# A change to a kernel

A Trainium2 kernel in Tile for eight cores. Each change is traced through the code before it is run; then its result is given, and at the end why.

## The inputs

From the reference program:

~~~python
kernel_name = 'mk_adj_preln_d2_adj_128_77babb'
~~~

The reference program's inputs, by name, type and shape, before any split over the cores:

~~~text
x: bfloat16 [8, 2048, 128]
adj: bfloat16 [2048, 2048]
L0_gnn_Theta1: bfloat16 [640, 128]
L0_gnn_bias: bfloat16 [128]
L1_gnn_w: bfloat16 [128, 128]
L1_gnn_a_src: bfloat16 [128]
L1_gnn_a_dst: bfloat16 [128]
~~~

## The kernel

This version passes the check below.

~~~python
from concourse import mybir, bass, libnrt
A = mybir.AluOpType
AF = mybir.ActivationFunctionType
BF = mybir.dt.bfloat16
F32 = mybir.dt.float32
E = mybir.EngineType
NB = 16
EPS = 1e-5
SAFE = 13.0
def input_shard_spec():
    return {"x": (("core_a", "core_b", "hbm"), None, None)}
def route(arm, dst_rank):
    lg = arm.logical - arm.logical % 8 + dst_rank
    lg %= libnrt.TRN2_NUM_CORES_PER_NODE
    pd = libnrt.logical_to_physical_core_id(lg, arm.node_id_4, trn_type="TRN2")
    ps = arm.pa.phys
    pa = libnrt.PhysicalAddress.from_phys(pd)
    assert pd // 8 == ps // 8
    return pa, libnrt.get_dma_mask_from_physical(ps, pd)
def arrivals(arm, dst_rank):
    n = 0
    base = arm.logical - arm.logical % 8
    pd = libnrt.logical_to_physical_core_id((base + dst_rank) % 128, arm.node_id_4, trn_type="TRN2")
    for r in range(1, 8):
        ps = libnrt.logical_to_physical_core_id((base + r) % 128, arm.node_id_4, trn_type="TRN2")
        n += libnrt.get_dma_mask_from_physical(ps, pd).bit_count()
    return n
def kernel(tc, ins, outs):
    nc = tc.nc
    x, adj = ins["x"], ins["adj"]
    out = outs[0]
    pid = nc.partition_id()
    def rows(ap):
        return ap.rearrange("(c p t) f -> p c t f", c=4, t=4)
    groups = [list(range(8))]
    with tc.sbuf_pool(name="sb", bufs=1) as sb, tc.sbuf_pool(name="wk", bufs=3) as wk, \
            tc.psum_pool(name="pp", bufs=2) as pp:
        xs = sb.tile([128, NB, 128], BF, name="xs")
        adjs = sb.tile([128, NB, 2048], BF, name="adjs")
        a = [adjs[:, k, :] for k in range(NB)]
        a2 = [adjs[:, 2 * k:2 * k + 2, :].rearrange("p a b -> p (a b)") for k in range(NB // 2)]
        th = sb.tile([128, 5, 128], BF, name="th")
        wext = sb.tile([128, 129], BF, name="wext")
        bias = sb.tile([128, 128], BF, name="bias")
        zer = sb.tile([128, 512], BF, name="zer")
        nc.vector.memset(zer[:], 0.0)
        asd = sb.tile([128, 2, 128], BF, name="asd")
        for c in range(4):
            nc.sync.dma_start(out=xs[:, 4 * c:4 * c + 4, :], in_=rows(x[0])[:, c])
        av = rows(adj)
        for k in range(NB):
            if k < NB - 1:
                nc.sync.dma_start(out=a[k], in_=av[:, k // 4, k % 4])
            else:
                for q in range(4):
                    nc.sync.dma_start(out=a[k][:, 512 * q:512 * q + 512], in_=av[:, k // 4, k % 4, 512 * q:512 * q + 512])
            if k == 2:
                nc.sync.dma_start(out=bias[:], in_=ins["L0_gnn_bias"].rearrange("(a f) -> a f", a=1).to_broadcast([128, 128]))
                nc.sync.dma_start(out=th[:], in_=ins["L0_gnn_Theta1"].rearrange("(m f) o -> f m o", m=5))
        nc.sync.dma_start(out=wext[:, 0:128], in_=ins["L1_gnn_w"][:, :])
        nc.sync.dma_start(out=asd[:, 0, :], in_=ins["L1_gnn_a_src"].rearrange("(a f) -> a f", a=1).to_broadcast([128, 128]))
        nc.sync.dma_start(out=asd[:, 1, :], in_=ins["L1_gnn_a_dst"].rearrange("(a f) -> a f", a=1).to_broadcast([128, 128]))
        evt = sb.tile([128, 8, 512], BF, name="evt")
        idn = sb.tile([128, 128], BF, name="idn")
        nc.gpsimd.memset(idn[:], 0.0)
        nc.gpsimd.affine_select(out=idn[:], in_=idn[:], pattern=[[-1, 128]], compare_op=A.not_equal,
                                fill=1.0, base=0, channel_multiplier=1)
        mone = sb.tile([128, 1], F32, name="mone")
        nc.gpsimd.memset(mone[:], -1.0)
        epst = sb.tile([128, 1], F32, name="epst")
        nc.gpsimd.memset(epst[:], EPS)
        def layernorm(src, dst, nd):
            n = src.shape[1]
            st = wk.tile([128, 4, 6], F32, name="st")
            mv = wk.tile([128, 4, 2], F32, name="mv")
            for t in range(n):
                nc.vector.bn_stats(st[:, t, :], src[:, t, :])
                nc.vector.bn_aggr(mv[:, t, :], st[:, t, :])
            rs = wk.tile([128, 4], F32, name="rs")
            nc.scalar.activation(rs[:, 0:n], mv[:, 0:n, 1], AF.Ln, bias=epst[:])
            nc.scalar.activation(rs[:, 0:n], rs[:, 0:n], AF.Exp, scale=-0.5)
            if nd < n:
                nm = wk.tile([128, 4], F32, name="nm")
                nc.vector.scalar_tensor_tensor(nm[:, nd:n], mv[:, nd:n, 0], -1.0, rs[:, nd:n], A.mult, A.mult)
            if nd:
                tmp = wk.tile([128, 4, 128], BF, name="lnt", bufs=1)
                for t in range(nd):
                    nc.vector.tensor_scalar(tmp[:, t, :], src[:, t, :], mv[:, t, 0:1], rs[:, t:t + 1], A.subtract, A.mult)
                nc.vector.tensor_scalar(dst[:, 0:nd, :], tmp[:, 0:nd, :], 0.0, None, A.max)
            for t in range(nd, n):
                nc.scalar.activation(dst[:, t, :], src[:, t, :], AF.Relu, bias=nm[:, t:t + 1], scale=rs[:, t:t + 1])
        nc.scalar.preload_act_table_set("natural_log_exp_and_others")
        h0 = [sb.tile([128, 4, 128], BF, name=f"h0_{c}") for c in range(4)]
        h0T = [sb.tile([128, 8, 128], BF, name=f"h0T_{c}") for c in range(2)]
        with tc.manual_schedule(engines={mybir.EngineType.Activation}):
            for c in range(4):
                layernorm(xs[:, 4 * c:4 * c + 4, :], h0[c][:], 4 if c == 0 else 2)
        t24 = wk.tile([128, 128], F32, name="t24", bufs=1)
        nc.vector.tensor_tensor(t24[:], th[:, 2, :], th[:, 4, :], A.add)
        thA = sb.tile([128, 128], BF, name="thA")
        nc.vector.tensor_tensor(thA[:], th[:, 0, :], t24[:], A.subtract)
        thB = sb.tile([128, 128], BF, name="thB")
        nc.vector.tensor_tensor(thB[:], th[:, 1, :], th[:, 3, :], A.add)
        thC = sb.tile([128, 128], BF, name="thC")
        nc.vector.tensor_scalar(thC[:], t24[:], 2.0, None, A.mult)
        mB = [sb.tile([128, 4, NB, 128], BF, name=f"mB{jc}") for jc in range(4)]
        wv = [a[k].rearrange("p (c q t) -> p c t q", c=4, t=4) for k in range(NB)]
        p1T = [sb.tile([128, 512], BF, name=f"p1T{c}") for c in range(4)]
        p1v = [p1T[c][:].rearrange("p (q t) -> p t q", t=4) for c in range(4)]
        xb = sb.tile([128, NB, 128], BF, name="xb")
        with tc.psum_pool(name="p1", bufs=1) as p1:
            acc = [p1.tile([128, 512], F32, name=f"acc{q}") for q in range(4)]
            for w in range(10):
                nc.tensor.matmul(acc[w % 4][:], lhsT=zer[:, 0:128], rhs=zer[:], start=True, stop=True)
            ms = tc.manual_schedule(engines={E.PE, E.DVE, E.Activation, E.Pool})
            Z = h0
            pz = [None] * 4
            def zB(c):
                pz[c] = pp.tile([128, 4, 128], F32, name=f"pz{c}", tag="pz" if c < 2 else "pt")
                for t in range(4):
                    nc.tensor.matmul(pz[c][:, t, :], lhsT=h0T[c // 2][:, 4 * (c % 2) + t, :], rhs=thB[:], start=(t == 0), stop=False,
                                     skip_group_check=True)
            mo = sb.tile([128, 4, 8, 128], BF, name="mo")
            par, sub = pid % 2, pid // 2
            def maskT(g):
                pt = pp.tile([128, 4, 2, 128], BF, name="pt")
                for m in range(2):
                    own = adjs[:, bass.ds(4 * g + 2 * m + par, 1), :].rearrange("p a (c q t) -> p c t (a q)", c=4, t=4)
                    for jc in range(4):
                        nc.tensor.transpose(pt[:, jc, m, :], own[:, jc, bass.ds(sub, 1), :].rearrange("p a q -> p (a q)"), idn[:])
                nc.vector.tensor_scalar(mo[:, :, 2 * g:2 * g + 2, :], pt[:], 0.0, None, A.is_gt)
            for k in range(NB):
                if k == NB - 1:
                    ms.__enter__()
                for q in range(4):
                    nc.tensor.matmul(acc[q][:], lhsT=h0[k // 4][:, k % 4, :], rhs=a[k][:, 512 * q:512 * q + 512],
                                     start=(k == 0), stop=(k == NB - 1))
                if k in (3, 7, 11):
                    maskT(k // 4)
                if k in (4, 5):
                    h = k - 4
                    pt = pp.tile([128, 8, 128], BF, name="pt")
                    for j in range(8):
                        nc.tensor.transpose(pt[:, j, :], h0[2 * h + j // 4][:, j % 4, :], idn[:])
                    nc.scalar.copy(h0T[h][:], pt[:])
                if k in (6, 7, 8, 9):
                    c = k - 6
                    px = pp.tile([128, 4, 128], F32, name="px", tag="pz")
                    for t in range(4):
                        nc.tensor.matmul(px[:, t, :], lhsT=h0T[c // 2][:, 4 * (c % 2) + t, :], rhs=thA[:], start=(t == 0), stop=True,
                                         skip_group_check=True)
                    for t in range(4):
                        nc.vector.tensor_tensor(xb[:, 4 * c + t, :], px[:, t, :], bias[:], A.add)
                if k in (10, 11, 12, 13):
                    zB(k - 10)
            def zC(c, ev):
                for t in range(4):
                    nc.tensor.matmul(pz[c][:, t, :], lhsT=p1v[c][:, t, :], rhs=thC[:], start=False, stop=True,
                                     skip_group_check=True)
                if ev:
                    ev(Z[c][:], pz[c][:])
                else:
                    nc.vector.tensor_copy(Z[c][:, 0:2, :], pz[c][:, 0:2, :])
                    nc.scalar.copy(Z[c][:, 2:4, :], pz[c][:, 2:4, :])
            cc_cm = tc.collective(replica_groups=groups, shared_outs=[m[:] for m in mB], sems=4)
            cc = cc_cm.__enter__()
            def bcast(jc):
                cc.remote_dma_broadcast_einops(mB[jc][:].rearrange("p j (h m) f -> p (j h) (m f)", h=2),
                                               mo[:, jc].rearrange("p a b -> p (a b)"),
                                               remote_sem=cc.sems[jc], repeat="R p f -> S p R f")
            nc.vector.tensor_copy(p1T[0][:], acc[0][:])
            nc.scalar.copy(p1T[1][:], acc[1][:])
            nc.vector.tensor_copy(p1T[2][:], acc[2][:])
            nc.scalar.copy(p1T[3][:, 0:256], acc[3][:, 0:256])
            zC(0, nc.scalar.copy)
            nc.vector.tensor_copy(p1T[3][:, 256:512], acc[3][:, 256:512])
            zC(1, nc.vector.tensor_copy)
            zC(2, nc.scalar.copy)
            zC(3, None)
        wa = sb.tile([128, 2], F32, name="wa")
        wsb = sb.tile([128, 128], BF, name="wsb")
        wsq = sb.tile([128, 4], BF, name="wsq")
        safe = sb.tile([128, 1], F32, name="safe")
        unsafe = sb.tile([128, 1], mybir.dt.int32, name="unsafe")
        flag = []
        def avec():
            for q in range(2):
                tmp = wk.tile([128, 128], F32, name="wtmp", bufs=1)
                nc.vector.tensor_tensor(tmp[:], wext[:, 0:128], asd[:, q, :], A.mult)
                nc.vector.reduce_sum(wa[:, q:q + 1], tmp[:], axis=mybir.AxisListType.X)
            nc.vector.memset(wsb[:], 1.0)
            nc.vector.tensor_tensor(wsq[:, 0:2], wa[:], wa[:], A.mult)
        def guard():
            pf = pp.tile([128, 2], F32, name="pf", tag="pt")
            nc.tensor.matmul(pf[:], lhsT=wsb[:], rhs=wsq[:, 0:2], start=True, stop=True)
            nc.vector.reduce_sum(safe[:], pf[:], axis=mybir.AxisListType.X)
            nc.vector.tensor_scalar(safe[:], safe[:], SAFE, None, A.is_le)
            nc.vector.tensor_scalar(unsafe[:], safe[:], -1.0, 1.0, A.mult, A.add)
            nc.vector.tensor_scalar(wa[:], wa[:], safe[:], None, A.mult)
            nc.vector.tensor_scalar(wext[:, 0:128], wext[:, 0:128], safe[:], None, A.mult)
            nc.vector.tensor_copy(wext[:, 128:129], wa[:, 1:2])
            nc.vector.tensor_scalar(wsb[:], wsb[:], wa[:, 0:1], None, A.mult)
        x1all = sb.tile([128, NB, 128], F32, name="x1")
        x1 = [x1all[:, 4 * c:4 * c + 4, :] for c in range(4)]
        hh = [sb.tile([128, 4, 129], BF, name=f"hh{c}") for c in range(4)]
        dq = [sb.tile([128, 4], F32, name=f"dq{c}") for c in range(4)]
        dv = [sb.tile([128, 4], F32, name=f"dv{c}") for c in range(4)]
        r = sb.tile([128, 4, 512], BF, name="r")
        h2T = [p1T[c][:].rearrange("p (a b) -> p a b", a=4) for c in range(4)]
        pzs, lns, sd = {}, {}, {}
        order = [[(u, k) for u in range(2) for k in range(17)],
                 [(u, k) for ks in (range(12), range(12, 17)) for u in range(2) for k in ks]]
        def hop2(g, lo, hi):
            c, h = g // 2, g % 2
            if lo == 0:
                pzs[g] = pp.tile([128, 2, 128], F32, name="pz")
            for n, (u, k) in list(enumerate(order[g == 0]))[lo:hi]:
                t = 2 * h + u
                o = pzs[g][:, u, :]
                if k < NB:
                    nc.tensor.matmul(o, lhsT=wv[k][:, c, t, :], rhs=Z[k // 4][:, k % 4, :], start=(n == 0), stop=False, skip_group_check=True)
                else:
                    nc.tensor.matmul(o, lhsT=idn[:], rhs=xb[:, 4 * c + t, :], start=False, stop=True, skip_group_check=True)
        def xv(g):
            return x1[g // 2][:, 2 * (g % 2):2 * (g % 2) + 2, :]
        def post1(g):
            nc.vector.scalar_tensor_tensor(xv(g), pzs[g][:], 0.0, xs[:, 2 * g:2 * g + 2, :], A.max, A.add)
            st = wk.tile([128, 4, 6], F32, name="st")
            mv = wk.tile([128, 4, 2], F32, name="mv")
            for t in range(2):
                nc.vector.bn_stats(st[:, t, :], xv(g)[:, t, :])
            for t in range(2):
                nc.vector.bn_aggr(mv[:, t, :], st[:, t, :])
            rs = wk.tile([128, 4], F32, name="rs")
            lns[g] = mv, rs
        def post1b(g):
            mv, rs = lns[g]
            nc.scalar.activation(rs[:, 0:2], mv[:, 0:2, 1], AF.Ln, bias=epst[:])
            nc.scalar.activation(rs[:, 0:2], rs[:, 0:2], AF.Exp, scale=-0.5)
        def post2(g):
            mv, rs = lns[g]
            nm = wk.tile([128, 4], F32, name="nm")
            nc.vector.scalar_tensor_tensor(nm[:, 0:2], mv[:, 0:2, 0], -1.0, rs[:, 0:2], A.mult, A.mult)
            h2 = wk.tile([128, 2, 128], BF, name="h2", bufs=3)
            for t in range(2):
                nc.scalar.activation(h2[:, t, :], xv(g)[:, t, :], AF.Relu, bias=nm[:, t:t + 1], scale=rs[:, t:t + 1])
            lns[g] = h2
        def post3(g):
            c, h = g // 2, g % 2
            pt = pp.tile([128, 2, 128], BF, name="pt")
            for t in range(2):
                nc.tensor.transpose(pt[:, t, :], lns[g][:, t, :], idn[:])
            nc.scalar.copy(h2T[c][:, 2 * h:2 * h + 2, :], pt[:])
        def post4(g, between=None):
            c, h = g // 2, g % 2
            b = slice(2 * h, 2 * h + 2)
            ps = pp.tile([128, 258], F32, name="ps", tag="pt")
            for t in range(2):
                nc.tensor.matmul(ps[:, 256 + t:257 + t], lhsT=h2T[c][:, 2 * h + t, :], rhs=wext[:, 128:129], start=True, stop=True)
            nc.tensor.matmul(ps[:, 0:256], lhsT=wsb[:], rhs=h2T[c][:, b, :].rearrange("p a b -> p (a b)"), start=True, stop=True)
            if between:
                between()
            ph = pp.tile([128, 2, 128], F32, name="ph", tag="pt")
            for t in range(2):
                nc.tensor.matmul(ph[:, t, :], lhsT=h2T[c][:, 2 * h + t, :], rhs=wext[:, 0:128], start=True, stop=True)
            nc.scalar.activation(dq[c][:, b], ps[:, 256:258], AF.Exp, scale=0.8)
            nc.scalar.activation(r[:, c].rearrange("p (h m q) -> p m h q", h=2, m=2)[:, h], ps[:, 0:256].rearrange("p (h q) -> p h q", h=2),
                                 AF.Exp, scale=0.8)
            nc.scalar.activation(dv[c][:, b], ps[:, 256:258], AF.Exp, scale=0.2)
            sd[g] = ph
        def post5(g, act=False):
            c, h = g // 2, g % 2
            for t in range(2):
                o, v = hh[c][:, 2 * h + t, 0:128], dv[c][:, 2 * h + t:2 * h + t + 1]
                if act or t == 1:
                    nc.scalar.activation(o, sd[g][:, t, :], AF.Copy, scale=v)
                else:
                    nc.vector.tensor_scalar(o, sd[g][:, t, :], v, None, A.mult)
            nc.scalar.copy(hh[c][:, 2 * h:2 * h + 2, 128], dv[c][:, 2 * h:2 * h + 2])
        spare = [evt[:].rearrange("p a b -> p (a b)")]
        def ts(jc, ics, b0=0, b1=4, h=None):
            ni = len(ics)
            if h is None:
                if ni == 2:
                    tt = spare.pop()
                else:
                    tt = wk.tile([128, 2048], BF, name="tt", bufs=3)[:]
                tt = tt[:, 0:2048 * ni].rearrange("p (n j f) -> p n j f", n=ni, j=4)
                h = {"tt": tt}
                for n, ic in enumerate(ics):
                    h[ic] = (mB[jc][:].rearrange("p j (h c m) f -> p c j h (m f)", h=2, c=4)[:, ic],
                             tt[:, n].rearrange("p j (h f) -> p j h f", h=2))
            for t in range(b0, b1):
                nc.vector.tensor_scalar(h["tt"][:, :, t, :], r[:, ics[0]:ics[-1] + 1, :], dq[jc][:, t:t + 1], 1.0, A.mult, A.max)
            return h
        zed = {}
        def zs(jc, ics, b0=0, b1=4, h=None):
            h = ts(jc, ics, 0, 0) if h is None else h
            for t in range(b0, b1):
                nc.scalar.activation(h["tt"][:, :, t, :], r[:, ics[0]:ics[-1] + 1, :],
                                     AF.Relu, scale=dq[jc][:, t:t + 1], bias=mone[:])
            for ic in ics:
                zed[jc, ic] = h[ic][1]
            return h
        def tm(h, ic, eng=None, b=slice(0, 4), z=False, i=slice(0, 256)):
            m, w = h[ic][0][:, b, :, i], h[ic][1][:, b, :, i]
            (eng or nc.vector).tensor_tensor(w if z else m, m, w, A.mult)
        def P(jc, jb, ic, ib):
            return mB[jc][:, jb, 8 * (ib % 2) + 2 * ic + ib // 2, :]
        pg = {}
        done = {}
        def gat(ic, jcs, p2, half=(0, 1)):
            if ic not in pg:
                pool, tag = [(p2, "pg0"), (p2, "pg1"), (pp, "pz"), (pp, "pt")][ic]
                pg[ic] = [pool.tile([128, 2, 129], F32, name=f"pg{ic}_{h}", tag=tag) for h in range(2)]
                done[ic] = [0, 0]
            for jc in jcs:
                jc, z = jc if isinstance(jc, tuple) else (jc, False)
                for h in half:
                    done[ic][h] += 1
                for jb in range(4):
                    for t in range(4):
                        if t // 2 in half:
                            n = done[ic][t // 2]
                            nc.tensor.matmul(pg[ic][t // 2][:, t % 2, :], lhsT=zed[jc, ic][:, jb, t % 2, 128 * (t // 2):128 * (t // 2) + 128] if z else P(jc, jb, ic, t),
                                             rhs=hh[jc][:, jb, :], start=(n == 1 and jb == 0 and t % 2 == 0),
                                             stop=(n == (4 if ic < 2 else 6) and jb == 3), skip_group_check=True)
        res = {}
        tmps, rcs = {}, {}
        def fin1(ic, hs=None):
            if ic not in tmps:
                tmps[ic] = wk.tile([128, 4, 128], F32, name="fint", bufs=1)
                rcs[ic] = wk.tile([128, 4], F32, name="rc")
            rc = rcs[ic]
            for h in range(2) if hs is None else [hs]:
                nc.vector.reciprocal(rc[:, 2 * h:2 * h + 2], pg[ic][h][:, :, 128])
                for t in range(2):
                    b = 2 * h + t
                    nc.scalar.activation(tmps[ic][:, b, :], pg[ic][h][:, t, 0:128], AF.Copy, scale=rc[:, b:b + 1])
        def slow():
            wide = a2
            d, e = [wide[k].bitcast(F32) for k in range(2)]
            ng, ar = wide[2][:, 0:2048], wide[2][:, 2048:4096]
            hs = wide[3][:, 0:2048].rearrange("p (k f) -> p k f", f=128)
            pe = wide[3][:, 2048:4096]
            pT = wide[4][:, 0:2048].rearrange("p (k f) -> p k f", f=128)
            w0, wr, ones = [wide[4][:, 2048 + 128 * n:2176 + 128 * n] for n in range(3)]
            aa = wide[4][:, 2432:2688].rearrange("p (q f) -> p q f", q=2)
            ws = wide[4][:, 2688:2689]
            v2 = wide[4][:, 2816:4096].bitcast(F32)
            tmp, wv2, sc, mx = v2[:, 0:128], v2[:, 128:130], v2[:, 130:130 + NB], v2[:, 150:152]
            nc.sync.dma_start(out=w0, in_=ins["L1_gnn_w"][:, :])
            for q, n in enumerate(["L1_gnn_a_src", "L1_gnn_a_dst"]):
                nc.sync.dma_start(out=aa[:, q, :], in_=ins[n].rearrange("(a f) -> a f", a=1).to_broadcast([128, 128]))
                nc.vector.tensor_tensor(tmp, w0, aa[:, q, :], A.mult)
                nc.vector.reduce_sum(wv2[:, q:q + 1], tmp, axis=mybir.AxisListType.X)
            nc.vector.tensor_copy(ws, wv2[:, 0:1])
            nc.vector.memset(ones, 1.0)
            nc.vector.tensor_scalar(wr, ones, wv2[:, 1:2], None, A.mult)
            for c in range(4):
                p = pp.tile([128, 4, 128], F32, name="pd", tag="pt")
                nc.tensor.matmul(p[:].rearrange("p a b -> p (a b)"), lhsT=wr, rhs=h2T[c][:, :, :].rearrange("p a b -> p (a b)"), start=True, stop=True)
                nc.vector.tensor_copy(d.rearrange("p (c q t) -> p c t q", c=4, t=4)[:, c], p[:])
                p = pp.tile([128, 4, 128], F32, name="pd", tag="pt")
                for t in range(4):
                    nc.tensor.matmul(p[:, t, :], lhsT=h2T[c][:, t, :], rhs=w0, start=True, stop=True)
                nc.vector.tensor_copy(hs[:, 4 * c:4 * c + 4, :], p[:])
            pv = pe.rearrange("p (c q t) -> p c t q", c=4, t=4)
            p = pp.tile([128, NB], F32, name="pc", tag="pt")
            for k in range(NB):
                nc.tensor.matmul(p[:, k:k + 1], lhsT=h2T[k // 4][:, k % 4, :], rhs=ws, start=(k == 0), stop=True, skip_group_check=True)
            nc.vector.tensor_copy(sc[:, 0:NB], p[:])
            with tc.For_i(0, NB) as k:
                nc.sync.dma_start(out=ar, in_=adj.rearrange("(s t) w -> s t w", t=4)[bass.ds((k // 4) * 128, 128), bass.ds(k % 4, 1), :]
                                  .rearrange("s a w -> s (a w)"))
                nc.vector.tensor_scalar(e, d, sc[:, bass.ds(k, 1)], None, A.add)
                nc.vector.scalar_tensor_tensor(e, e, 0.2, e, A.mult, A.max)
                nc.vector.tensor_scalar(ng, ar, 0.0, -1e38, A.is_le, A.mult)
                nc.vector.tensor_tensor(e, e, ng, A.add)
                nc.vector.reduce_max(mx[:, 0:1], e, axis=mybir.AxisListType.X)
                nc.vector.tensor_scalar(mx[:, 0:1], mx[:, 0:1], -1.0, None, A.mult)
                nc.scalar.activation(pe, e, AF.Exp, bias=mx[:, 0:1])
                nc.vector.reduce_sum(mx[:, 1:2], pe, axis=mybir.AxisListType.X)
                nc.vector.reciprocal(mx[:, 1:2], mx[:, 1:2])
                for b in range(2):
                    p = pp.tile([128, 8, 128], BF, name="pq", tag="pt")
                    for j in range(8):
                        nc.tensor.transpose(p[:, j, :], pv[:, 2 * b + j // 4, j % 4, :], idn[:])
                    nc.vector.tensor_copy(pT[:, 8 * b:8 * b + 8, :], p[:])
                p = pp.tile([128, 128], F32, name="po", tag="pt")
                for j in range(NB):
                    nc.tensor.matmul(p[:], lhsT=pT[:, j, :], rhs=hs[:, j, :], start=(j == 0), stop=(j == NB - 1))
                xk = x1all[:, bass.ds(k, 1), :].rearrange("p a f -> p (a f)")
                nc.vector.scalar_tensor_tensor(xk, p[:], mx[:, 1:2], xk, A.mult, A.add)
        def fin2(ic, h=None):
            if ic not in res:
                res[ic] = wk.tile([128, 4, 128], BF, name="res", bufs=4)
            b = slice(0, 4) if h is None else slice(2 * h, 2 * h + 2)
            nc.vector.tensor_tensor(res[ic][:, b, :], tmps[ic][:, b, :], x1[ic][:, b, :], A.add)
        def fin(ic, h):
            if ic not in res:
                res[ic] = wk.tile([128, 4, 128], BF, name="res", bufs=4)
            rc = wk.tile([128, 4], F32, name="rc")
            nc.vector.reciprocal(rc[:, 0:2], pg[ic][h][:, :, 128])
            for t in range(2):
                b = 2 * h + t
                nc.vector.scalar_tensor_tensor(res[ic][:, b, :], pg[ic][h][:, t, 0:128], rc[:, t:t + 1],
                                               x1[ic][:, b, :], A.mult, A.add)
        ov = out[:, :, :].rearrange("r (c p t) f -> c r p (t f)", c=4, t=4)
        def send(ic, lo=0, hi=4, sem=None):
            sem = ex[0].sems[ic if sem is None else sem]
            lo, hi = 128 * lo, 128 * hi
            src = res[ic][:].rearrange("p a b -> p (a b)")[:, lo:hi]
            for arm in tc.SwitchCoreId([E.Pool], n=256):
                if arm.logical % 8:
                    pa, mask_ = route(arm, 0)
                    ex[0].remote_dma(ev[ic][:, arm.logical % 8, lo:hi], src, remote_sem=sem, pid=pa.pnc, routing_id=pa.rid,
                                     dma_engine_mask=mask_)
                else:
                    if ic == 0:
                        ex[0].wait_entry_barrier(synchronizes=ev)
                    ex[0].wait_inc(sem, arrivals(arm, 0), acquire=[ev[ic][:, 1:8, lo:hi]])
            nc.sync.dma_start(out=ov[ic][0][:, lo:hi], in_=src, cond=pid == 0)
            nc.sync.dma_start(out=ov[ic][1:8, :, lo:hi].rearrange("r p f -> p r f"), in_=ev[ic][:, 1:8, lo:hi], cond=pid == 0)
        ex = []
        ev = [v.rearrange("p (r f) -> p r f", r=8) for v in a2[0:3]] + [evt[:]]
        with tc.psum_pool(name="p2", bufs=2) as p2:
            PL = nc.gpsimd
            maskT(3)
            for jc in range(4):
                bcast(jc)
            avec()
            hop2(0, 0, 34)
            H = {}
            def tsq(key, jc, ics, j0, j1):
                for t in range(j0, j1):
                    def f(t=t):
                        H[key] = ts(jc, ics, t, t + 1, H.get(key))
                    yield f
            def arrive(jc):
                return 0, 0, lambda: cc.wait_inc(cc.sems[jc], 16, acquire=[mB[jc][:]])
            queue = [(.26, 1, f) for f in tsq("00", 0, [0], 0, 4)]
            queue += [arrive(0), (0, 1, lambda: tm(H["00"], 0, PL))]
            queue += [(.26, 2, f) for f in tsq("10", 1, [0], 0, 2)]
            queue += [arrive(1), (0, 2, lambda: tm(H["10"], 0, PL, slice(0, 2)))]
            queue += [(.26, 3, f) for f in tsq("10", 1, [0], 2, 4)]
            queue += [(0, 3, lambda: tm(H["10"], 0, PL, slice(2, 4)))]
            queue += [(.26, 3, f) for f in tsq("01", 0, [1], 0, 4)]
            queue += [(0, 3, lambda: tm(H["01"], 1, PL))]
            queue += [(.26, 3, f) for f in tsq("11", 1, [1], 0, 4)]
            queue += [(.57, 3, lambda b=b: tm(H["11"], 1, b=slice(b, b + 2))) for b in (0, 2)]
            queue += [(.4, 4, f) for f in tsq("2", 2, [0, 1], 0, 2)]
            queue += [(.4, 5, f) for f in tsq("2", 2, [0, 1], 2, 4)]
            queue += [arrive(2), (0, 5, lambda: tm(H["2"], 1, PL))]
            queue += [(.57, 5, lambda b=b: tm(H["2"], 0, b=slice(b, b + 2))) for b in (0, 2)]
            def work(budget, half):
                while queue and queue[0][1] <= half and budget >= queue[0][0] - .05:
                    c, _, f = queue.pop(0)
                    f()
                    budget -= c
            for g in range(7):
                post1(g)
                if g > 0:
                    work(1.2, g - 2)
                    hop2(g + 1, 0, 10)
                    if g == 2:
                        flag.append(nc.values_load(unsafe[0:1, 0:1], min_val=0, max_val=1))
                    post3(g - 1)
                    post1b(g)
                    hop2(g + 1, 10, 20)
                    post4(g - 1)
                    post2(g)
                    work(.6, g - 2)
                    post5(g - 1)
                    hop2(g + 1, 20, 34)
                    if g < 6:
                        work(.6, g - 1)
                else:
                    post1b(g)
                    post2(g)
                    hop2(g + 1, 0, 30)
                    guard()
                    hop2(g + 1, 30, 34)
            post1(7)
            spare.extend(a2[3:])
            gat(0, [0], p2)
            post3(6)
            post1b(7)
            gat(0, [1], p2, (0,))
            post4(6)
            post2(7)
            gat(2, [0], p2)
            post3(7)
            gat(0, [1], p2, (1,))
            work(9, 5)
            post4(7, lambda: gat(1, [0], p2, (0,)))
            gat(1, [0], p2, (1,))
            cc.wait_inc(cc.sems[3], 16, acquire=[mB[3][:]])
            post5(6, True)
            post5(7, True)
            gat(2, [2], p2)
            gat(0, [2], p2)
            gat(1, [1], p2)
            T3 = ts(3, [0, 1])
            T0 = zs(0, [2, 3])
            tm(T3, 0)
            gat(0, [3], p2)
            tm(T3, 1)
            with tc.If(flag[0], preferred_fallthrough_block=True):
                slow()
            fin1(0)
            T1 = ts(1, [2, 3], 0, 3)
            fin2(0)
            ts(1, [2, 3], 3, 4, T1)
            tm(T0, 2, PL, slice(0, 2), z=True)
            cc_cm.__exit__(None, None, None)
            cc_cm = tc.collective(replica_groups=groups, shared_outs=ev, sems=6)
            ex.append(cc_cm.__enter__())
            tm(T0, 2, PL, slice(2, 4), z=True)
            gat(1, [2, 3], p2)
            send(0)
            T2 = zs(2, [2, 3], 0, 2)
            tm(T0, 3, PL, slice(0, 2), z=True)
            tm(T1, 2)
            fin1(1)
            zs(2, [2, 3], 2, 4, T2)
            gat(3, [0, 2], p2)
            T4 = ts(3, [2, 3])
            fin2(1)
            tm(T4, 2)
            tm(T2, 2, z=True)
            tm(T0, 3, PL, slice(2, 4), z=True)
            send(1)
            tm(T1, 3, PL, slice(0, 2))
            tm(T1, 3, PL, slice(2, 4))
            gat(2, [1, (0, True)], p2)
            gat(3, [(0, True)], p2, (0,))
            gat(2, [3], p2)
            gat(3, [(0, True)], p2, (1,))
            gat(2, [(2, True)], p2, (0,))
            gat(2, [(2, True)], p2, (1,))
            tm(T4, 3)
            fin1(2, 0)
            tm(T2, 3, i=slice(0, 128), z=True)
            fin2(2, 0)
            send(2, 0, 2)
            gat(3, [3], p2)
            fin1(2, 1)
            tm(T2, 3, i=slice(128, 256), z=True)
            fin2(2, 1)
            send(2, 2, 4, 5)
            gat(3, [1, (2, True)], p2, (0,))
            gat(3, [1, (2, True)], p2, (1,))
            fin(3, 0)
            send(3, 0, 2)
            fin(3, 1)
            send(3, 2, 4, 4)
        ms.__exit__(None, None, None)
        cc_cm.__exit__(None, None, None)
~~~

## The check

Each version is built for the chip and then run in the instruction-level simulator with its race detector on. The run must end, and the outputs must be finite and agree with the reference within bounds. A version can fail by a data race, a semaphore race, a deadlock, NaN or inf, wrong values, a read of memory that it has not written, or a refusal by the build. The simulator fills memory that was never written with NaN and refuses most reads of bytes that still belong to an earlier tile. Tile gives a tile its slot at its first write; tiles of one tag take their slots in the order in which the code first writes them, while other ready work may be reordered; a deadlock over slots is found when the kernel is built. The race detector takes semaphore waits and drains, with what follows from them, as order. Queue order serves between TensorE's matmuls and transposes, except in the row-tile case below; on another engine it does not order a compute instruction's write after an earlier compute instruction's read, whatever the distance. It also counts as data races, when nothing orders them, two engines on one PSUM bank and 32-partition quadrant, reads included; two matmuls from different row tiles of one tiling mode into one bank and quadrant; and two Pool instructions in which different Q7 cores both read or both write the same 16 partitions, the cores being counted from each operand's start partition. A wait on an engine's compute instruction covers its earlier compute instructions. Most reads of SBUF or PSUM bytes last written under another tensor's name are refused, padding included.

## Change 1, to the kernel above

~~~diff
--- before.py
+++ after.py
@@ -426,11 +426,12 @@
         ev = [v.rearrange("p (r f) -> p r f", r=8) for v in a2[0:3]] + [evt[:]]
         with tc.psum_pool(name="p2", bufs=2) as p2:
             PL = nc.gpsimd
+            hop2(0, 0, 12)
             maskT(3)
             for jc in range(4):
                 bcast(jc)
             avec()
-            hop2(0, 0, 34)
+            hop2(0, 12, 34)
             H = {}
             def tsq(key, jc, ics, j0, j1):
                 for t in range(j0, j1):
@@ -461,7 +462,7 @@
             for g in range(7):
                 post1(g)
                 if g > 0:
-                    work(1.2, g - 2)
+                    work(.9 if g < 6 else .6, g - 2)
                     hop2(g + 1, 0, 10)
                     if g == 2:
                         flag.append(nc.values_load(unsafe[0:1, 0:1], min_val=0, max_val=1))
@@ -470,7 +471,7 @@
                     hop2(g + 1, 10, 20)
                     post4(g - 1)
                     post2(g)
-                    work(.6, g - 2)
+                    work(.35, g - 2)
                     post5(g - 1)
                     hop2(g + 1, 20, 34)
                     if g < 6:
@@ -482,7 +483,7 @@
                     guard()
                     hop2(g + 1, 30, 34)
             post1(7)
-            spare.extend(a2[3:])
+            spare[:0] = a2[3:]
             gat(0, [0], p2)
             post3(6)
             post1b(7)
~~~

### Trace

1. The diff, hunk by hunk.
 - Hunk 1: `hop2(0, 0, 34)` splits into `(0, 0, 12)` before `maskT(3)` and `(0, 12, 34)` after `avec()`. It touches `pzs[0]` (tag "pz"), `Z`, `wv` and the "pt" tile of `maskT(3)`.
 - Hunk 2: the first `work` budget 1.2 becomes .9 (.6 at g=6).
 - Hunk 3: the second budget .6 becomes .35. Both shift `ts`/`tm` emission, tag "tt" and `spare`.
 - Hunk 4: `spare.extend(a2[3:])` becomes a front insertion.

2. Hunk 1, indices. `order[g == 0]` is `order[1]`. Entries 0..11 are u=0, k=0..11; entries 12..23 are u=1, k=0..11; 24..28 are u=0, k=12..16; 29..33 are u=1, k=12..16. The slices [0:12] and [12:34] cover 34 entries once. `lo == 0` allocates only in the first call; the second finds `pzs[0]`.

3. Does interleaving break accumulation in that bank? Only n=0 has `start=True`. The transposes of `maskT(3)` write a "pt" slot, another bank. The Trainium skill's PSUM page says a start clears only the bank holding the output, so u=0's partial sum survives and u=1's first matmul overwrites on clear bits. The sum is kept.

4. Can the earlier PE work deadlock? It reads `Z[0..2]`, evacuated by `zC(0..2)` on ACT and DVE, all issued earlier. Its slot is that of `pz[0]`, freed by `nc.scalar.copy` into `Z[0]`. "pt" keeps the order `pz[2]`, `pz[3]`, `maskT(3)`. Nothing among those twelve matmuls needs `mo`, a broadcast or another core. The broadcasts merely start later.

5. Queue with the new budgets; an item goes if budget >= cost - .05 and its half is allowed.
 - g=1: nothing. g=2: only `work(.6, 1)` pops, taking "00" t0, t1 (.08 left).
 - g=3: `work(.9, 1)` takes "00" t2, t3, `arrive(0)`, Pool `tm` "00"; next is half 2. `work(.6, 2)` takes "10" t0, t1, `arrive(1)`, Pool `tm`.
 - g=4: `work(.6, 3)` takes "10" t2, t3 and Pool `tm`.
 - g=5: .9 takes "01" t0..t2 (.12 left); .35 takes t3 and Pool `tm`; `work(.6, 4)` takes "11" t0, t1.
 - g=6: `work(.6, 4)` takes "11" t2, t3 (.08 left); .35 is under .52, so nothing.

6. Is anything consumed before it is emitted? Left for `work(9, 5)`: two `tm` "11" (1.14), four "2" (1.6), `arrive(2)`, a Pool `tm`, two `tm` (1.14): 3.88 < 9, halves at most 5, so it drains. Before it stand `gat(0,[0])`, `gat(0,[1])` and `gat(2,[0])`: `tm` "00", both `tm` "10" and `arrive(0)` were emitted by g=4. `gat(1,[0])` comes in `post4(7)`, after `tm` "01" (g=5). `gat(1,[1])` and the jc=2 gathers follow the drain.

7. Are operands ready earlier than needed? Halves are unchanged; "2" t2, t3 read `dq[2]` of g=4, 5, written by `post4(5)` in g=6. `r[:, 0:2]` comes from g=0..3. "11" t0 runs at g=5 after `post4(4)`, needing g=2, 3.

8. Slots of "tt", bufs=3: first writes in order "00", "10", "01", "11". "11" waits for the Pool `tm` of "00", emitted at g=3, whose arrival needs only broadcasts emitted before the loop. No cycle.

9. Does "2" now take another buffer? Formerly at g=6, 1.2 took both `tm` "11" and .6 took "2" t0, popping `evt`. Now the pop falls after hunk 4. `spare` is then `a2[3:] + [evt]`, and `pop()` takes the last, `evt`. Later pops: T3 `a2[7]`, T0 `a2[6]`, T1 `a2[5]`, T2 `a2[4]`, T4 `a2[3]`, as before. With `extend` "2" would have taken `a2[7]`; the insertion removes that.

10. Shared bytes: late `tm` "11" writes `mB[1]` ic 1 while `gat(0,[1])` reads ic 0; columns `8*h + 2*ic + m` are disjoint. `evt` as `ev[3]` enters the second collective after both `tm` of "2", as before. The waits on `cc.sems[0..2]` stay in order, one each.

11. Forecast: no fault is found. The riskiest new access is the late `spare.pop()` for "2", closed by `spare[:0] = a2[3:]` leaving `evt` last. A pass is expected.

Verdict before the run: it passes the check (chance of passing: 93 in 100).

### Result

The version passed the check.

## Why change 1 passed

A near version failed with a data race:

~~~text
concourse.bass_interp.WorkerRaceCondition: Worker process crashed during simulation: 1 (exit code 1)
Worker 1 raised bass_rust.RaceCondition: Multi-core race on evt_146: prior op issued by core 1, current op issued by core 0 (detected on core 0)
WRITE(evt_146) without proper synchronization with prior op WRITE(evt_146) that updates collective_7_88 to 40, but this WRITE only waited on collective_7_88 >= 0.
[cut]
~~~

From that version to this one:

~~~diff
--- before.py
+++ after.py
@@ -484,5 +484,5 @@
                     hop2(g + 1, 30, 34)
             post1(7)
-            spare.extend(a2[3:])
+            spare[:0] = a2[3:]
             gat(0, [0], p2)
             post3(6)
~~~

The easiest place to break is which buffer `ts("2")` pops. With the budgets .9/.6 and .35, the g=6 calls stop after "11" t2, t3 (.08 left, then .35 against the .57 item's .52). So "2" is emitted only in `work(9, 5)`, after `a2[3:]` has joined `spare`, and `spare.pop()` takes the list's last entry.

`spare[:0] = a2[3:]` keeps `evt` last, so "2" gets `evt` and T3, T0, T1, T2, T4 get `a2[7]` down to `a2[3]`. Every use of `evt` as scratch then ends in the three `tm(H["2"], ...)` calls (one on Pool, two on VectorE), before `cc_cm.__exit__` and the second collective that shares `ev`, whose last element is `evt[:]`.

With `spare.extend(a2[3:])`, "2" takes `a2[7]`, the next four pops take `a2[6]` to `a2[3]`, and the sixth, T4 = `ts(3, [2, 3])`, takes `evt`. T4 comes after that collective opens, when core 0's `evt` is the landing place of `send(3, ...)` from other cores. The message fits: a write of `evt_146` issued by core 1, then one by core 0 that waited only for `collective_7_88 >= 0`. The message names no instructions, but in that version the only writes of `evt` that core 0 issues are T4's four in `ts(3, [2, 3])`, and the only ones that core 1 issues into core 0's `evt` are the remote writes of `send(3, ...)`.

On a chip. No chip run of this version is shown, and a pass in the simulator leaves that open.

The trace in hindsight. The forecast was right. Step 9 decided it: it counted the late pop and showed that the front insertion leaves `evt` last. It listed T4 at `a2[3]` correctly but did not say that the old `extend` would give T4 `evt`; the near version's run shows that consequence. Step 10 miscounts: it says "both `tm`" of "2" where the code emits three, as step 6 counts; its conclusion stands, since all three come before the second collective. The budgets of step 5 recount as written, and the 3.88 of step 6 is 1.14 + 1.6 + 1.14. The pass settles the doubts over the split `hop2(0, ...)` and the "tt" slots for the checker.

To carry over. When a change to emission budgets moves a `pop()` across the line that refills its list, list every later pop with the buffer it receives, and check that none after a collective opens receives one of its shared outputs.
